# A change to a kernel

A Trainium2 kernel in raw Bass. Each change is traced through the code before it is run; then its result is given, and at the end why.

## The inputs

From the reference program:

~~~python
kernel_name = 'mk_macaron_d1_jaxref_r8_eb19ef'
_drawn_inputs = setup_inputs
def setup_inputs(seed: int=0):
    np.random.seed(seed)
    _w = jnp.asarray
    def _L0_attn_setup():
        import jax, jax.numpy as jnp
        import numpy as np
        B, T, C, H = (4, 256, 128, 16)
        D = C // H
        SCALE = float(np.sqrt(C / H))
        key = jax.random.key(seed)
        ks = jax.random.split(key, 6)
        s = 0.02
        return {'X': jax.random.normal(ks[0], (B, T, C), dtype=jnp.float32), 'Wq': jax.random.normal(ks[1], (C, C), dtype=jnp.float32) * s, 'Wk': jax.random.normal(ks[2], (C, C), dtype=jnp.float32) * s, 'Wv': jax.random.normal(ks[3], (C, C), dtype=jnp.float32) * s, 'Wo': jax.random.normal(ks[4], (C, C), dtype=jnp.float32) * s, 'bo': jax.random.normal(ks[5], (C,), dtype=jnp.float32) * s}
    _L0_attn_in = _L0_attn_setup()
    def _L0_ffn_setup():
        import jax, jax.numpy as jnp
        import numpy as np
        BLOCK = 16
        _GRID = jnp.array([0.0, 0.5, 1.0, 1.5, 2.0, 3.0, 4.0, 6.0], dtype=jnp.float32)
        _MID = jnp.array([0.25, 0.75, 1.25, 1.75, 2.5, 3.5, 5.0], dtype=jnp.float32)
        def fp4_quant_dequant(x):
            shape = x.shape
            xb = x.reshape(shape[:-1] + (shape[-1] // BLOCK, BLOCK))
            scale = jnp.max(jnp.abs(xb), axis=-1, keepdims=True) / 6.0
            scale = jnp.maximum(scale, jnp.float32(1e-12))
            xn = xb / scale
            idx = jnp.searchsorted(_MID, jnp.abs(xn))
            q = _GRID[idx] * jnp.sign(xn) * scale
            return q.reshape(shape)
        def fp4_linear(x, w):
            xq = fp4_quant_dequant(x)
            wq = fp4_quant_dequant(w)
            return jnp.einsum('bsk,nk->bsn', xq, wq)
        key = jax.random.key(seed)
        k1, k2, k3, k4 = jax.random.split(key, 4)
        H, I = (128, 352)
        x = jax.random.normal(k1, (4, 512, H), dtype=jnp.float32)
        w_gate = jax.random.normal(k2, (I, H), dtype=jnp.float32) * 0.02
        w_up = jax.random.normal(k3, (I, H), dtype=jnp.float32) * 0.02
        w_down = jax.random.normal(k4, (H, I), dtype=jnp.float32) * 0.02
        return {'x': x, 'w_gate': w_gate, 'w_up': w_up, 'w_down': w_down}
    _L0_ffn_in = _L0_ffn_setup()
    _d = {'L0_attn_X': _L0_attn_in['X'], 'L0_attn_Wq': _L0_attn_in['Wq'], 'L0_attn_Wk': _L0_attn_in['Wk'], 'L0_attn_Wv': _L0_attn_in['Wv'], 'L0_attn_Wo': _L0_attn_in['Wo'], 'L0_attn_bo': _L0_attn_in['bo'], 'L0_ffn_w_gate': _L0_ffn_in['w_gate'], 'L0_ffn_w_up': _L0_ffn_in['w_up'], 'L0_ffn_w_down': _L0_ffn_in['w_down']}
    _x0 = _d['L0_attn_X']
    _d['L0_attn_X'] = jax.random.normal(jax.random.fold_in(jax.random.key(seed), 1), (16, 256, 128), dtype=_x0.dtype)
    del _x0
    return _d
def setup_inputs(seed=0):
    import zlib
    import numpy as np
    out = dict(_drawn_inputs(seed))
    spreads = {}
    factors = {'L0_attn_Wq': 8.0,
     'L0_attn_Wk': 8.0,
     'L0_attn_Wv': 7.223,
     'L0_attn_Wo': 7.073,
     'L0_ffn_w_gate': 5.66,
     'L0_ffn_w_up': 5.501,
     'L0_ffn_w_down': 5.522}
    for name, (base, spread) in spreads.items():
        noise = np.random.default_rng([zlib.crc32(name.encode()), seed]).standard_normal(out[name].shape)
        drawn = base * np.exp(spread * noise) if base else spread * noise
        out[name] = jnp.asarray(drawn.astype(out[name].dtype))
    for name, factor in factors.items():
        out[name] = (out[name] * factor).astype(out[name].dtype)
    return out
~~~

## The kernel

This version passes the check below. Parts that the changes do not touch are left out, as marked.

~~~python
from contextlib import ExitStack
import numpy as np
import concourse.bass as bass
from concourse import mybir
F32 = mybir.dt.float32
BF16 = mybir.dt.bfloat16
I16 = mybir.dt.int16
ALU = mybir.AluOpType
ACT = mybir.ActivationFunctionType
AX_X = mybir.AxisListType.X
P = 128
T = 256
NT = T // P
H = 16
D = 8
BLOCK = 16
HG = 4
GROUPS = H // HG
# ... lines 19 to 25 stand in the diff
ROWS = SROWS + MASK_ROWS
VW = 32
SLOT = VW // 2
PAIRS = GROUPS // 2
EPS = 1e-5
SCALE_MIN = 1e-12
BELOW_ONE = float(np.float32(1.0) - np.float32(2.0) ** -24)
EXP_BITS = 0x4080
MAGIC_MUL, MAGIC_ADD = 48.0, 80.0
QSTEPS = 8
QEXPS = 6
NORMED = 4
FFN_LAG = {step: lag for lag, steps in enumerate((
    "lnS",
    "lnV lnN",
    "xq xr",
    "xT gu0 h0 gu1 h1",
    "hq hr",
    "",
    "hT0 hT1 dn0 dn1",
)) for step in steps.split()}
FFN_ORDER = "hT0 xT hT1 lnV xq gu0 lnS hq gu1 dn0 xr h0 hr h1 lnN dn1".split()
FFN2_ORDER = "hT0 xT hT1 xq gu0 lnN hq hs gu1 dn0 xr h0 xa hr h1 dn1".split()
FFN2_LAG = {"xa": 0, "hs": FFN_LAG["hr"]}
FFN2_LAG.update({step: max(0, lag - 1) for step, lag in FFN_LAG.items() if step not in ("lnS", "lnV")})
AMAX_AHEAD = 5
WHOLE_BEFORE = 2
FFN_UNROLL = 2
ALONE = FFN_LAG["hq"] - FFN_LAG["xq"]
LAST_ORDER = "hT0 dn0 hT1 dn1".split()
HALF_STEPS = 9
ATT_LAG = {step: lag for lag, steps in enumerate((
    "lnS lnA lnE",
    "lnN bias xT xTc qk c1 split c2",
    "third stack v",
    "",
    "S0 S1 S2 S3 S4 S5 S6 S7 S8 S9 S10 S11",
    "nmS nm ST0 ST1 ST2 ST3 ST4",
    "ST5 ST6 ST7 ST8 ST9 ST10 ST11 AV0 AV1 AV2 AV3 oc0 oc1",
    "oT0 oT1 n0 n1 yT yTc wo wa sS sA sE",
)) for step in steps.split()}
ATT_ORDER = """
nmS ST5 S0 oT0 third  ST6 n0 S1  ST7 nm lnN S2 stack  ST8 S3 oT1 n1 AV0 AV1 bias
ST9 oc0 xT S4  ST10 xTc lnS S5 yT  yTc ST11 lnA S6  ST0 lnE S7 wo qk c1
ST1 wa S8  ST2 split S9 AV2 AV3  ST3 c2 oc1 sS S10 v  ST4 sA S11 sE
""".split()
ATT_UNROLL = 4
PART_TURNS = 2
# ... lines 74 to 79 stand in the diff
NM_BUSY = {0: 8, 1: 5}
FFN_TURN = " ".join(f"f.{step}" for step in FFN_ORDER)
WARM = """
f.hT0 f.xT lnN f.hT1 f.xq f.gu0 xT xTc f.lnV f.gu1 qk c1 third f.hq f.h0 f.h1 lnS lnA split lnE f.xr f.lnS f.dn0 f.hr f.lnN f.dn1 v c2 stack
"""
FIRST_SCORES = """
third f.hT0 f.xT lnN f.hT1 f.xq f.gu0 xT xTc f.gu1 qk c1 f.dn0 f.dn1 f.hq f.h0 f.h1 split f.hr f.xr v c2 stack
"""
FIRST_REST = "f.hT0 f.hT1 f.dn0 f.dn1 f.hq f.hr"
REST_TRANSPOSES = "f.hT0 f.hT1 f.dn0 f.dn1"
REST_SCORES = "S0 S1 S2 lnS S3 f.hT0 S4 lnA S5 f.hT1 S6 lnE S7 f.dn0 S8 f.dn1 S9 S10 S11"
FULL = " ".join(ATT_ORDER)
FFN_TO_ATT = [(13, None, FFN_TURN), (14, 0, WARM), (15, 1, WARM), (16, 2, WARM), (17, 3, WARM), (18, 4, FIRST_SCORES),
              (19, None, FIRST_REST), (20, None, REST_TRANSPOSES), (21, 4, REST_SCORES), (None, 1, "bias"), (None, 2, "bias"),
              (None, 3, "bias"), (None, 4, "bias"), (None, 5, FULL), (None, 6, FULL), (None, 7, FULL)]
LAST_PROBS = "nmS ST5 oT0 n0  ST6 nm f.xq  ST7 oT1  ST8  ST9 n1  ST10  ST11 AV0 yT f.xr"
LAST_RESIDUAL = "f.lnN f.xa  ST0  ST1 AV1 oc0 yTc  ST2 AV2  ST3  ST4 AV3 wo f.xq oc1 wa sS sA sE"
LAST_VALUES = """
ST5  ST6 f.xT  ST7 oT0 n0  ST8  ST9 AV0  ST10  ST11 f.xr f.gu0 AV1 f.gu1 oT1 n1 oc0 yT yTc AV2 AV3 f.h0 wo f.h1 wa oc1
"""
SECOND_GATES = "f.xT f.xq f.gu0 oT0 f.gu1 f.hq n0 f.xr f.h0 f.h1 f.hr f.lnN f.xa"
THIRD_GATES = "f.hs f.xT f.xq f.gu0 oT1 f.gu1 f.hq n1"
THIRD_PRODUCTS = "f.xr f.h0 f.h1 f.hr f.lnN f.xa yT"
FOURTH_GATES = "f.hs f.hT0 f.xT f.hT1 f.xq f.gu0 yTc f.gu1 wo f.dn0 f.hq wa"
FOURTH_PRODUCTS = "f.xr f.h0 sS f.h1 sA sE f.lnN f.xa f.hr f.dn1"
ATT_TO_FFN = [(0, 16, FULL.replace("ST4", "f.lnN f.xa ST4")), (1, 17, FULL.replace("ST4", "f.lnN f.xa ST4")), (None, 18, FULL), (None, 19, FULL),
              (1, 20, LAST_PROBS), (2, 20, LAST_RESIDUAL), (2, 21, LAST_VALUES), (3, 22, SECOND_GATES),
              (4, 22, THIRD_GATES), (None, 21, "sS sA sE"), (4, 22, THIRD_PRODUCTS), (5, 22, FOURTH_GATES), (5, 22, FOURTH_PRODUCTS)]
VECTOR_COPIES = {"oc0": (14, 15), "oc1": (14,), "yTc": (13, 14), "f.xT": (0,)}
WOVEN_THIRDS = 3
BEHIND_EXPS = 12
# ... lines 111 to 113 left out
ATT_BANK = {"oT0": "at0", "oT1": "at0", "yT": "at0", "wo": "at0", "nm": "at1", "xT": "at1", "qk": "at1", "v": "at1"}
# ... lines 115 to 117 left out
SERIES = {k: (k, 0, 1) for k in ("xT", "qk", "v", "nm", "yT", "wo")}
# ... lines 119 to 131 left out
        s, back = (earlier[0], 0) if earlier else (later[0], 1)
        return s, it - back - ATT_LAG[s]
    for back in range(it + 1):
# ... lines 135 to 138 left out
def first(b, n):
    return isinstance(b, int) and b < n
# ... lines 141 to 156 left out
def wait_apart(eng, semaphore, n, passed):
    eng.wait_ge(semaphore, n)
    if not isinstance(n, int):
        eng.sem_inc(passed, 1)
class Pipeline:
    def __init__(self, order, lag, unroll, batches, steps, end=None):
# ... lines 163 to 165 left out
        self.end = end or self.start + (batches - self.start) // unroll * unroll
# ... lines 167 to 181 left out
def all_phases(eng, ffn1, att, ffn2, last, done=0):
# ... lines 183 to 195 left out
        for name in order.split():
            pipeline, it, step = (ffn, ffn_it, name[2:]) if name.startswith("f.") else (att, att_it, name)
            if it is not None and 0 <= it - pipeline.lag[step] < pipeline.batches:
                assert (pipeline is ffn, it, step) not in woven
                woven.add((pipeline is ffn, it, step))
                pipeline.step(step, it, it)
    for pipeline, n in ((ffn, 0), (att, 1)):
        for it in {turn[n] for turn in turns} - {None}:
            for step, lag in pipeline.lag.items():
                assert (pipeline is ffn, it, step) in woven or not 0 <= it - lag < pipeline.batches, (it, step)
def macaron_kernel(nc, X, Wq, Wk, Wv, Wo, bo, Wg, Wu, Wd, out):
    NB, _, C = X.shape
    I = Wg.shape[0]
    KT = -(-I // P)
    KLAST = I - (KT - 1) * P
    SCALE = 1.0 / float(np.sqrt(C / H))
    LNSTEPS = 2 * NT + 1
    N_STORED = 3
    N_LOADED = 3
    assert C == P == H * D and X.shape[1] == T
    x_dram = X.rearrange("b (j p) c -> p b j c", p=P)
    out_dram = out.rearrange("b (j p) c -> p b j c", p=P)
    ctx = ExitStack()
    with ctx:
        def sb(name, shape, dt=F32, home=ctx):
            return home.enter_context(nc.sbuf_tensor(name, shape, dt))
        def sem(name):
            return ctx.enter_context(nc.semaphore(name))
        x_all = sb("x_all", [P, NB, NT, C])
        ident = sb("ident", [P, P])
# ... lines 226 to 232 stand in the diff
        wqkvo = sb("wqkvo", [P, 4, C])
        wqk = sb("wqk", [P, 2, D, H])
        wguT = sb("wguT", [P, 2, I])
        wdT = sb("wdT", [P, KT, C])
        class QuantBuffers:
            def __init__(self, n, m, turns, home=ctx):
                self.m, self.blocks = m, m // BLOCK
                self.amax, self.inv = (sb(f"{n}_{k}", [P, m // BLOCK], F32, home) for k in ("amax", "inv"))
                self.scale = sb(f"{n}_scale", [P, turns, m // BLOCK], F32, home)
                self.normed = sb(f"{n}_normed", [P, m], F32, home)
                self.odd, self.exps, self.magic, self.sum = (
                    sb(f"{n}_{k}", [P, m], BF16, home) for k in ("odd", "exps", "magic", "sum"))
                self.grid = sb(f"{n}_grid", [P, turns, m], BF16, home)
                self.out = sb(f"{n}_out", [P, turns, m], F32, home)
                self.step = sem(f"{n}_step")
                self.magic_ready = sem(f"{n}_magic_ready")
                self.ready = sem(f"{n}_ready")
        class NormBuffers:
            def __init__(self, n, turns, kept=1):
                self.kept = kept
                self.stats, self.mv = sb(f"{n}_stats", [P, NT, 6]), sb(f"{n}_mv", [P, NT, 2])
                self.var_eps, self.rstd = sb(f"{n}_var_eps", [P, NT]), sb(f"{n}_rstd", [P, kept, NT])
                self.mean_neg = sb(f"{n}_mean_neg", [P, NT])
                if turns:
                    self.out = sb(f"{n}_out", [P, turns, NT * C])
                self.shift = sb(f"{n}_shift", [P, kept, NT])
                self.step = sem(f"{n}_step")
                self.rstd_ready = sem(f"{n}_rstd_ready")
                self.mean_neg_ready = sem(f"{n}_mean_neg_ready")
                self.shift_ready = sem(f"{n}_shift_ready")
                self.out_ready = sem(f"{n}_out_ready")
        wn = 3 * KT * P
        weights_only = ExitStack()
        w_raw = sb("w_raw", [P, wn], home=weights_only)
        wn_gu = 2 * KT * P
        wquant = QuantBuffers("w", wn_gu, 1, weights_only)
        dquant = QuantBuffers("wd", wn - wn_gu, 1, weights_only)
        weights_only.close()
        probs = sb("probs", [P, CHUNKS, 512])
        oT = sb("oT", [P, OT_TURNS, PAIRS, T])
        fln = NormBuffers("fln", 2)
        f_sum, f_squares, f_unused = sb("f_sum", [P, NT]), sb("f_squares", [P, NT]), sb("f_unused", [P, 2 * NT, C], BF16)
        xquant = QuantBuffers("xq", NT * C, 2)
        hquant = QuantBuffers("hq", NT * I, 2)
        f_xT = sb("f_xT", [P, 2, T])
        f_silu = sb("f_silu", [P, NT, I])
        f_h = sb("f_h", [P, NT, I])
        f_hT = sb("f_hT", [P, KT, T])
        aln = NormBuffers("aln", 1)
        gln = NormBuffers("gln", 0, NB)
        a_xT = sb("a_xT", [P, XT_TURNS, T])
        qk_rest = sb("qk_rest", [P, 2 * T])
        qk_parts = sb("qk_parts", [P, PART_TURNS, PARTS, 2 * T], BF16)
# ... lines 286 to 298 stand in the diff
        q_dram = nc.dram_tensor("q_parts", (ATT_UNROLL, PARTS, D, H, T), BF16, kind="Internal").ap()
        k_dram = nc.dram_tensor("k_parts", (ATT_UNROLL, 2 * PARTS - 1, D, H, T), BF16, kind="Internal").ap()
        banks = [ctx.enter_context(nc.psum_tensor(f"bank{i}", [P, 512], F32)) for i in range(8)]
        s0, s1, s2, st0, st1, ot0, at0, at1 = banks
        att_ps = {"s0": s0, "s1": s1, "s2": s2, "st0": st0, "st1": st1, "ot0": ot0, "at0": at0, "at1": at1}
        def ffn_pipeline(base, steps):
            if base:
                return Pipeline(FFN2_ORDER, FFN2_LAG, FFN_UNROLL, NB, steps)
            return Pipeline(FFN_ORDER, FFN_LAG, FFN_UNROLL, NB, steps, FFN1_END)
        class FfnBanks:
            def __init__(self, gate, up, xT, hT, dn):
                self.gate, self.up, self.xT, self.hT, self.dn = gate, up, xT, hT, dn
        ffn1_ps = FfnBanks(gate=(s0, s2), up=(s1, st0), xT=st1, hT=at0, dn=ot0)
        ffn2_ps = FfnBanks(gate=(s0, at1), up=(s1, s2), xT=at1, hT=st0, dn=st1)
        X_CHUNKS = [(0, 2), (2, 6), (6, NB)]
        x_loaded = [sem(f"x_loaded{i}") for i in range(len(X_CHUNKS))]
        w_cleared, w_loaded, wd_loaded, wa_loaded, bias_loaded = (
            sem("w_cleared"), sem("w_loaded"), sem("wd_loaded"), sem("wa_loaded"), sem("bias_loaded"))
        v_cleared = sem("v_cleared")
        wqk_ready, consts, ones_ready, ones_stacked = sem("wqk_ready"), sem("consts"), sem("ones_ready"), sem("ones_stacked")
        mask_q_ready, mask_k_ready, masks_stacked = sem("mask_q_ready"), sem("mask_k_ready"), sem("masks_stacked")
        wT_filled, wT_read = sem("wT_filled"), sem("wT_read")
        h_half_ready, x_amax_ready = sem("h_half_ready"), sem("x_amax_ready")
        f_sum_ready, f_squares_ready, f_var_ready = sem("f_sum_ready"), sem("f_squares_ready"), sem("f_var_ready")
        f_xT_filled, f_xT_read = sem("f_xT_filled"), sem("f_xT_read")
        gu_filled = [sem(f"gu{j}_filled") for j in range(NT)]
        silu_ready = [sem(f"gu{j}_silu_ready") for j in range(NT)]
        h_ready = [sem(f"gu{j}_h_ready") for j in range(NT)]
        hT_filled = [sem(f"hT{j}_filled") for j in range(NT)]
        hT_read = [sem(f"hT{j}_read") for j in range(NT)]
        dn_filled, x_ready = sem("dn_filled"), sem("x_ready")
        series = sorted({name for name, _, _ in SERIES.values()})
        filled = {k: sem(f"{k}_filled") for k in series}
# ... lines 332 to 334 left out
        parts_stored, stacks_loaded, bias_added = sem("parts_stored"), sem("stacks_loaded"), sem("bias_added")
        nm_step, nm_loaded, masked, inv_ready = sem("nm_step"), sem("nm_loaded"), sem("masked"), sem("inv_ready")
        stored = sem("stored")
        last_step, last_ready, last_filled, last_x = sem("last_step"), sem("last_ready"), sem("last_filled"), sem("last_x")
        LAST = NB - 1
        last_dn = (st1, ot0)
        def halved(base, b):
            return base and isinstance(b, int) and b == LAST
        def alone(b):
            return isinstance(b, int) and b + ALONE >= NB
        passed_act = sem("passed_act")
        passed_sp, passed_pool, passed_dve, passed_pe = sem("passed_sp"), sem("passed_pool"), sem("passed_dve"), sem("passed_pe")
        CONSTS = 8
        block = ctx.enter_context(nc.Block())
        @block.sync
        def _(sp):
            def load_x(n):
                lo, hi = X_CHUNKS[n]
                sp.dma_start(x_all[:, lo:hi], x_dram[:, lo:hi]).then_inc(x_loaded[n], 16)
            load_x(0)
            raw = w_raw[:, :].rearrange("p (t c) -> p t c", c=P)
            for n, w in ((0, Wg), (KT, Wu)):
                sp.dma_start(raw[:, n:n + KT - 1, :], w[0:(KT - 1) * P, :].rearrange("(t p) c -> p t c", p=P)).then_inc(w_loaded, 16)
                sp.dma_start(raw[0:KLAST, n + KT - 1, :], w[(KT - 1) * P:I, :]).then_inc(w_loaded, 16)
            load_x(1)
            sp.dma_start(w_raw[:, wn_gu:wn_gu + I], Wd).then_inc(wd_loaded, 16)
            load_x(2)
            for n, w in enumerate((Wq, Wk, Wv, Wo)):
                sp.dma_start(wqkvo[:, n, :], w).then_inc(wa_loaded, 16)
            for j in range(NT):
                sp.dma_start(bias2[:, j, :], bo.rearrange("(o c) -> o c", o=1).to_broadcast([P, C])).then_inc(bias_loaded, 16)
            words = v_stack_words.shape[2]
            sp.wait_ge(consts, 7)
            sp.dma_start(v_stack_words, zeros_bf[:, 0:HG, :].rearrange("p h k -> p (h k)").unsqueeze(1)
# ... lines 369 to 375 stand in the diff
                             rows[:, :].unsqueeze(1).to_broadcast([MASK_ROWS, ATT_UNROLL * H, T])).then_inc(masks_stacked, 16)
            def stack(b, s, it):
                wait_apart(sp, parts3_ready, b + 1, passed_sp)
                if not first(b, 1):
                    wait_apart(sp, stacks_loaded, 16 * N_LOADED * b, passed_sp)
                for parts, first_part, n, lo in ((q_dram, 0, PARTS, 0), (k_dram, 0, PARTS, T), (k_dram, PARTS, PARTS - 1, T)):
                    sp.dma_start(parts[s, first_part:first_part + n].rearrange("i d h t -> (d h) i t"),
                                 qk_parts[:, s % PART_TURNS, 0:n, lo:lo + T]).then_inc(parts_stored, 16)
                wait_apart(sp, parts_stored, 16 * N_STORED * (b + 1), passed_sp)
                if not first(b, ATT_UNROLL):
                    wait_apart(sp, filled["ST"], CHUNKS * (b - ATT_UNROLL + 1), passed_sp)
                part = D * H * T
                for stack, parts, apart in ((q_stack, q_dram[s], 0), (k_stack, k_dram[s], part)):
                    turns = bass.AP(parts.tensor, parts.offset, [[H * T, PARTS * D], [apart, PARTS], [1, H * T]])
# ... lines 390 to 397 stand in the diff
                    wait_apart(sp, filled["ST"], CHUNKS * (b - NM_TURNS + 1), passed_sp)
                sp.dma_start(q_stack[QROWS:SROWS, s, :, :], nmT[:, s, :]).then_inc(nm_loaded, 16)
            att = Pipeline(ATT_ORDER, ATT_LAG, ATT_UNROLL, NB, {"stack": stack, "nm": load_nm})
            att.peeled(range(att.start))
            att.loop(sp)
            att.peeled(range(att.end, att.stop))
            with sp.Fori(0, LAST, 1) as b:
                wait_apart(sp, x_ready, b + NB + 1, passed_sp)
                sp.dma_start(out_dram[:, b, :, :], x_all[:, b, :, :]).then_inc(stored, 16)
            for j in range(NT):
                sp.wait_ge(last_x, j + 1)
                sp.dma_start(out_dram[:, LAST, j, :], x_all[:, LAST, j, :]).then_inc(stored, 16)
            sp.wait_ge(stored, 16 * (LAST + NT))
        @block.gpsimd
        def _(pool):
            nc.gpsimd.memset(ones[:, :], 1.0).then_inc(ones_ready, 1)
            nc.gpsimd.memset(half_power[:, :], -0.5).then_inc(consts, 1)
            nc.gpsimd.memset(minus_one[:, :], -1.0).then_inc(consts, 1)
            nc.gpsimd.memset(ident[:, :], 0.0).then_inc(consts, 1)
            nc.gpsimd.memset(ident_bf[:, :], 0.0).then_inc(consts, 1)
            nc.gpsimd.memset(zeros_bf[:, :, :], 0.0).then_inc(consts, 1)
            pool.wait_ge(consts, 5)
            nc.gpsimd.affine_select(out=ident[:, :], in_=ident[:, :], compare_op=ALU.not_equal, fill=1.0,
                                    base=0, pattern=[[-1, P]], channel_multiplier=1).then_inc(consts, 1)
            nc.gpsimd.affine_select(out=ident_bf[:, :], in_=ident_bf[:, :], compare_op=ALU.not_equal, fill=1.0,
                                    base=0, pattern=[[-1, P]], channel_multiplier=1).then_inc(consts, 1)
            def inverse_std(ln, n):
                pool.wait_ge(ln.step, LNSTEPS * (n + 1))
                nc.gpsimd.tensor_tensor(ln.mean_neg[:, :], ln.mv[:, :, 0], minus_one[:, :], ALU.mult).then_inc(ln.mean_neg_ready, 1)
                at = n
# ... lines 428 to 435 left out
            def rescale(q, n, s):
                pool.wait_ge(q.step, QSTEPS * (n + 1))
                nc.gpsimd.tensor_tensor(
                    q.out[:, s, :].rearrange("p (n k) -> p n k", k=BLOCK), q.grid[:, s, :].rearrange("p (n k) -> p n k", k=BLOCK),
                    q.scale[:, s, :].unsqueeze(2).to_broadcast([P, q.blocks, BLOCK]), ALU.mult).then_inc(q.ready, 1)
            def rescale_half(j, s, ready):
                n = hquant.blocks // NT
                nc.gpsimd.tensor_tensor(
                    hquant.out[:, s, I * j:I * j + I].rearrange("p (n k) -> p n k", k=BLOCK),
                    hquant.grid[:, s, I * j:I * j + I].rearrange("p (n k) -> p n k", k=BLOCK),
                    hquant.scale[:, s, n * j:n * j + n].unsqueeze(2).to_broadcast([P, n, BLOCK]), ALU.mult).then_inc(ready, 1)
# ... lines 447 to 492 left out
            def third_parts(b, s, it):
# ... lines 494 to 496 left out
                nc.gpsimd.tensor_tensor(qk_parts[:, s % PART_TURNS, 2, :], qk_rest[:, :], qk_parts[:, s % PART_TURNS, 1, :],
                                        ALU.subtract).then_inc(parts3_ready, 1)
# ... lines 499 to 526 left out
            nc.gpsimd.memset(v_slots(0, ATT_UNROLL)[:, :, :, D:D + 1], 1.0).then_inc(consts, 1)
# ... lines 528 to 536 left out
            all_phases(pool, ffn1, Pipeline(ATT_ORDER, ATT_LAG, ATT_UNROLL, NB, pool_steps), ffn2, {}, 4)
        @block.scalar
        def _(act):
# ... lines 540 to 550 left out
            def ffn(base, ps):
# ... lines 552 to 578 left out
                def down(b, s, it):
                    act.wait_ge(dn_filled, b + base + 1)
                    nc.scalar.copy(x_all[:, b, :, :].rearrange("p j c -> p (j c)"), ps.dn[:, 0:NT * C]).then_inc(x_ready, 1)
                def x_copy(b, s, it):
# ... lines 583 to 587 left out
                    nc.scalar.copy(f_xT[:, s, :], ps.xT[:, 0:T]).then_inc(f_xT_read, 1)
# ... lines 589 to 595 left out
                def h_copy(j):
                    def f(b, s, it):
# ... lines 598 to 601 left out
                        nc.scalar.copy(f_hT[:, 0:KT - 1, cols],
                                       ps.hT[:, 0:(KT - 1) * P].rearrange("p (t c) -> p t c", c=P)).then_inc(hT_read[j], 1)
                        nc.scalar.copy(f_hT[0:KLAST, KT - 1, cols], ps.hT[0:KLAST, (KT - 1) * P:KT * P]).then_inc(hT_read[j], 1)
# ... lines 605 to 610 left out
                    steps.update({f"gu{j}": gate_silu(j), f"hT{j}": h_copy(j)})
                return ffn_pipeline(base, steps)
            def wait_filled(step, b):
                k, n = count(step, b)
                act.wait_ge(filled[k], n)
                return att_ps[ATT_BANK[step]], taken[k]
            def a_norm(b, s, it):
                norm_apply(aln, aln, 0, b, b, (filled["xT"], b) if not first(b, 1) else None)
            def a_x_copy(b, s, it):
                ps, done = wait_filled("xT", b)
                if not first(b, XT_TURNS):
                    act.wait_ge(filled["v"], b - XT_TURNS + 1)
                nc.scalar.copy(a_xT[:, s % XT_TURNS, :], ps[:, 0:T]).then_inc(done, 1)
            def first_parts(b, s, it):
                ps, _ = wait_filled("qk", b)
                if not first(b, PART_TURNS):
                    act.wait_ge(parts_stored, 16 * N_STORED * (b - PART_TURNS + 1))
                nc.scalar.copy(qk_parts[:, s % PART_TURNS, 0, :], ps[:, :]).then_inc(parts1_ready, 1)
            def second_parts(b, s, it):
                act.wait_ge(taken["qk"], b + 1)
                nc.scalar.copy(qk_parts[:, s % PART_TURNS, 1, :], qk_rest[:, :]).then_inc(parts2_ready, 1)
            def v_copy(b, s, it):
                ps, done = wait_filled("v", b)
                if first(b, 1):
                    act.wait_ge(consts, CONSTS)
                if not first(b, ATT_UNROLL):
                    act.wait_ge(filled["AV"], GROUPS * (b - ATT_UNROLL + 1))
                nc.scalar.copy(v_slots(s, 1)[:, :, :, 0:D],
                               ps[:, 0:T].rearrange("p (j h d) -> p j h d", j=NT, d=D)).then_inc(done, 1)
            def nm_copy(b, s, it):
# ... lines 641 to 647 stand in the diff
                    ps, done = wait_filled(f"ST{c}", b)
                    if in_tail(c, b):
                        ps = att_ps[TAIL_BANKS[TAIL.index((b, c))]]
                    if not first(b, 1):
                        act.wait_ge(filled["AV"], GROUPS * (b - 1) + g + 1)
                    nc.scalar.activation(probs[:, c, :], ps[:, :], ACT.Exp, scale=SCALE).then_inc(done, 1)
                return f
            def o_copy(pair):
                def f(b, s, it):
                    if copied_by_vector(f"oc{pair}", b):
                        return
                    act.wait_ge(filled["AV"], GROUPS * b + 2 * pair + 2)
                    if not first(b, OT_TURNS):
                        act.wait_ge(filled["oT"], NT * (b - OT_TURNS + 1))
                    nc.scalar.copy(oT[:, s % OT_TURNS, pair, :], att_ps[AV_BANK][:, 0:T]).then_inc(taken["AV"], 1)
                return f
            def y_copy(b, s, it):
                if copied_by_vector("yTc", b):
                    return
                ps, done = wait_filled("yT", b)
                if not first(b, 1):
                    act.wait_ge(filled["wo"], b)
                nc.scalar.copy(yT[:, :], ps[:, 0:T]).then_inc(done, 1)
            ffn1, ffn2 = ffn(0, ffn1_ps), ffn(NB, ffn2_ps)
            act.wait_ge(consts, 1)
            nc.scalar.activation(f_silu[:, 0, 0:NT], half_power[:, :], ACT.Silu)
            ffn1.peeled([0, 1, 2])
            act.wait_ge(wT_filled, 1)
            for n in range(2):
                nc.scalar.copy(wguT[:, n, :], banks[n][:, 0:I]).then_inc(wT_read, 1)
# ... lines 678 to 681 left out
            steps = {"lnN": a_norm, "xTc": a_x_copy, "c1": first_parts, "c2": second_parts, "v": v_copy, "nm": nm_copy, "yTc": y_copy}
            steps.update({f"ST{c}": exp(c) for c in range(CHUNKS)})
            steps.update({f"oc{pair}": o_copy(pair) for pair in range(PAIRS)})
            def last_copy(j):
                def f():
                    act.wait_ge(last_filled, j + 1)
                    nc.scalar.copy(x_all[:, LAST, j, :], last_dn[j][:, 0:C]).then_inc(last_x, 1)
# ... lines 689 to 691 left out
            all_phases(act, ffn1, Pipeline(ATT_ORDER, ATT_LAG, ATT_UNROLL, NB, steps), ffn2, last, 5)
        @block.vector
        def _(dve):
# ... lines 695 to 697 left out
            def quantise(*jobs, x_with_amax=None):
# ... lines 699 to 702 left out
                for q, s, n, src, released, ready in jobs:
                    if q is not x_with_amax:
                        for source in ready:
                            dve.wait_ge(*source)
                        nc.vector.tensor_reduce(q.amax[:, :], blocks(q, src), AX_X, ALU.max, apply_absolute_value=True).then_inc(q.step, 1)
# ... lines 708 to 719 left out
                for q, s, n, src, released, ready in jobs:
                    wait(q, n, 3)
                    nc.vector.scalar_tensor_tensor(out=blocks(q, q.normed[:, :]), in0=blocks(q, src), scalar=BELOW_ONE,
                                                   in1=q.inv[:, :].unsqueeze(2).to_broadcast([P, q.blocks, BLOCK]),
                                                   op0=ALU.mult, op1=ALU.mult).then_inc(q.step, 1)
                for q, s, n, src, released, ready in jobs:
                    wait(q, n, 4)
                    upper = q.normed[:, :].bitcast(I16).rearrange("p (n two) -> p n two", two=2)[:, :, 1]
                    nc.vector.tensor_scalar(q.odd[:, :].bitcast(I16), upper, 1, None, ALU.bitwise_or).then_inc(q.step, 1)
# ... lines 729 to 732 left out
            def round_fp4(*jobs, magic_here=()):
# ... lines 734 to 740 left out
                for q, s, n in jobs:
                    dve.wait_ge(q.step, QSTEPS * n + QEXPS + 1)
                    nc.vector.tensor_tensor(q.grid[:, s, :], q.sum[:, :], q.magic[:, :], ALU.subtract).then_inc(q.step, 1)
# ... lines 744 to 763 left out
            def round_weights(q, x_job):
                round_fp4(x_job, (q, 0, 0), magic_here=(xquant,))
                dve.wait_ge(q.step, QSTEPS)
                nc.vector.tensor_tensor(q.out[:, 0, :].rearrange("p (n k) -> p n k", k=BLOCK),
                                        q.grid[:, 0, :].rearrange("p (n k) -> p n k", k=BLOCK),
                                        q.scale[:, 0, :].unsqueeze(2).to_broadcast([P, q.blocks, BLOCK]), ALU.mult).then_inc(q.ready, 1)
            def quantise_half(j, s):
# ... lines 771 to 775 left out
                nc.vector.tensor_reduce(q.amax[:, blk], blocks(f_h[:, j, :]), AX_X, ALU.max, apply_absolute_value=True).then_inc(last_step, 1)
# ... lines 777 to 783 left out
                nc.vector.scalar_tensor_tensor(out=blocks(q.normed[:, cols]), in0=blocks(f_h[:, j, :]), scalar=BELOW_ONE,
                                               in1=q.inv[:, blk].unsqueeze(2).to_broadcast([P, n, BLOCK]),
                                               op0=ALU.mult, op1=ALU.mult).then_inc(last_step, 1)
                dve.wait_ge(last_step, done + 4)
                upper = q.normed[:, cols].bitcast(I16).rearrange("p (n two) -> p n two", two=2)[:, :, 1]
                nc.vector.tensor_scalar(q.odd[:, cols].bitcast(I16), upper, 1, None, ALU.bitwise_or).then_inc(last_step, 1)
# ... lines 790 to 797 left out
                nc.vector.tensor_tensor(q.grid[:, s, cols], q.sum[:, cols], q.magic[:, cols], ALU.subtract).then_inc(last_step, 1)
            def ffn(base, ps):
# ... lines 800 to 843 left out
                        nc.vector.tensor_tensor(f_h[:, j, :], f_silu[:, j, :], ps.up[j][:, 0:I], ALU.mult).then_inc(h_ready[j], 1)
                    return f
                def x_copy(b, s, it):
                    if base and copied_by_vector("f.xT", b):
                        dve.wait_ge(f_xT_filled, b + base + 1)
                        dve.wait_ge(gu_filled[NT - 1], b + base - 1)
                        nc.vector.tensor_copy(f_xT[:, s, :], ps.xT[:, 0:T]).then_inc(f_xT_read, 1)
                def x_amax(b, s, it):
                    if first(b, AMAX_AHEAD):
                        return
                    dve.wait_ge(fln.out_ready, NT * (b + base + 1))
                    nc.vector.tensor_reduce(xquant.amax[:, :], fln.out[:, s, :].rearrange("p (n k) -> p n k", k=BLOCK), AX_X, ALU.max,
                                            apply_absolute_value=True).then_inc(x_amax_ready, 1)
                steps = {"xq": quantise_x, "xr": round_x, "hq": quantise_both, "hr": round_both, "xT": x_copy}
                steps.update({f"h{j}": gate_up(j) for j in range(NT)})
                if base:
                    steps["xa"] = x_amax
                return ffn_pipeline(base, steps)
            def wait_filled(step, b):
                k, n = count(step, b)
                dve.wait_ge(filled[k], n)
                return att_ps[ATT_BANK[step]], taken[k]
            def a_stats(b, s, it):
                dve.wait_ge(x_ready, b + 1)
                norm_stats(aln, b, b)
            def rest(b, s, it):
                dve.wait_ge(parts1_ready, b + 1)
                if not first(b, 1):
                    dve.wait_ge(parts3_ready, b)
                nc.vector.tensor_tensor(qk_rest[:, :], att_ps[ATT_BANK["qk"]][:, :], qk_parts[:, s % PART_TURNS, 0, :],
                                        ALU.subtract).then_inc(taken["qk"], 1)
# ... lines 875 to 897 stand in the diff
                    v = ps[:, 0:H * SLOT].rearrange("p (h w) -> p h w", w=SLOT)
                    if not first(b, 1):
                        dve.wait_ge(filled["yT"], b)
                    nc.vector.reciprocal(row_inv[:, j, :], v[:, :, D]).then_inc(inv_ready, 1)
                    dve.wait_ge(inv_ready, NT * b + j + 1)
                    nc.vector.tensor_tensor(y[:, j, :].rearrange("p (h d) -> p h d", d=D), v[:, :, 0:D],
                                            row_inv[:, j, :].unsqueeze(2).to_broadcast([P, H, D]), ALU.mult).then_inc(done, 1)
                return f
            def wo_add(b, s, it):
                ps, done = wait_filled("wo", b)
                dve.wait_ge(bias_added, b + 1)
                xb = x_all[:, b, :, :].rearrange("p j c -> p (j c)")
                nc.vector.tensor_tensor(xb, ps[:, 0:NT * C], xb, ALU.add).then_inc(done, 1)
            def o_copy(pair):
                def f(b, s, it):
                    if copied_by_vector(f"oc{pair}", b):
                        dve.wait_ge(filled["AV"], GROUPS * b + 2 * pair + 2)
                        dve.wait_ge(filled["oT"], NT * (b - OT_TURNS + 1))
                        nc.vector.tensor_copy(oT[:, s % OT_TURNS, pair, :], att_ps[AV_BANK][:, 0:T]).then_inc(taken["AV"], 1)
                return f
            def y_copy(b, s, it):
                if copied_by_vector("yTc", b):
                    ps, done = wait_filled("yT", b)
                    dve.wait_ge(filled["wo"], b)
                    nc.vector.tensor_copy(yT[:, :], ps[:, 0:T]).then_inc(done, 1)
            def out_stats(b, s, it):
                wait_apart(dve, taken["wo"], b + 1, passed_dve)
                norm_stats(gln, b, b)
            ffn1, ffn2 = ffn(0, ffn1_ps), ffn(NB, ffn2_ps)
            steps = {"sS": out_stats, "sA": lambda b, s, it: norm_aggregate(gln, b),
# ... lines 928 to 932 left out
            all_phases(dve, ffn1, Pipeline(ATT_ORDER, ATT_LAG, ATT_UNROLL, NB, steps), ffn2, {})
        @block.tensor
        def _(pe):
            def keep_busy(bank, times):
                for _ in range(times):
                    nc.tensor.matmul(bank[:, :], zeros_bf[:, 0, :], zeros_bf[:, :, :].rearrange("p h k -> p (h k)"), start=True, stop=True)
# ... lines 939 to 956 left out
            def ffn(base, ps):
                def x_transpose(b, s, it):
                    n = b + base
                    if base:
                        if first(b, 1):
                            pe.wait_ge(taken["nm"], NB)
# ... lines 963 to 1036 left out
            def bank_for(step, b, it):
# ... lines 1038 to 1048 left out
                return att_ps[ATT_BANK[step]], filled[SERIES[step][0]]
# ... lines 1050 to 1054 left out
                last.then_inc(done, 1)
            def qk(b, s, it):
                ps, done = bank_for("qk", b, it)
                if first(b, 1):
                    pe.wait_ge(wqk_ready, 4)
                pe.wait_ge(taken["xT"], b + 1)
                for n in range(2):
                    last = nc.tensor.matmul(ps[:, T * n:T * n + T], wqk[:, n].rearrange("c d h -> c (d h)"), a_xT[:, s % XT_TURNS, :], start=True, stop=True)
                last.then_inc(done, 1)
            def v(b, s, it):
                ps, done = bank_for("v", b, it)
                pe.wait_ge(taken["xT"], b + 1)
                for j in range(NT):
                    last = nc.tensor.matmul(ps[:, C * j:C * j + C], a_xT[:, s % XT_TURNS, P * j:P * j + P], wqkvo[:, 2, :], start=True, stop=True)
                last.then_inc(done, 1)
            def scores(c):
                j, h0, n = (0, 4 * c, 4) if c < 4 else (1, 2 * (c - 4), 2)
                keys = P * (j + 1)
                def f(b, s, it):
                    ps, done = bank_for(f"S{c}", b, it)
                    if c == 0 and first(b, 1):
                        pe.wait_ge(ones_stacked, 16)
                        pe.wait_ge(masks_stacked, 16 * 2)
                    if c == 0:
                        pe.wait_ge(stacks_loaded, 16 * N_LOADED * (b + 1))
                    for h in range(n):
                        last = nc.tensor.matmul(ps[:, keys * h:keys * h + keys], q_stack[0:ROWS, s, h0 + h, P * j:P * j + P],
                                                k_stack[0:ROWS, s, h0 + h, 0:keys], start=True, stop=True)
                    last.then_inc(done, 1)
                return f
            def nm_transpose(b, s, it):
# ... lines 1086 to 1095 stand in the diff
                def f(b, s, it):
                    if in_tail(c, b):
                        bank = TAIL_BANKS[TAIL.index((b, c))]
                        name, n = scores_taken_before(bank, b, c)
                        pe.wait_ge(taken[name], n)
                        ps, done = att_ps[bank], filled["ST"]
                    else:
                        ps, done = bank_for(f"ST{c}", b, it)
                    if c == 0:
                        pe.wait_ge(nm_loaded, 16 * (b + 1))
                    heads, k0, q0 = (range(2 * r, 2 * r + 2), 0, 0) if r < 2 else (range(HG), P, P)
                    w = T - q0
                    for n, h in enumerate(heads):
                        last = nc.tensor.matmul(ps[:, w * n:w * n + w], k_stack[0:SROWS, s, HG * g + h, k0:k0 + P],
                                                q_stack[0:SROWS, s, HG * g + h, q0:T], start=True, stop=True)
                    last.then_inc(done, 1)
                return f
            def attend(g):
                pair, half = g // 2, g % 2
                def window(s, j, i):
                    head = 2 * HG * pair + 2 * i + half
                    at = VW * head + (0 if half else SLOT)
                    return v_stack[:, s, j, at:at + VW]
                def f(b, s, it):
                    ps = att_ps[AV_BANK]
                    if half == 0:
                        if g == 0 and first(b, 1):
                            pe.wait_ge(x_ready, NB)
                        else:
                            pe.wait_ge(taken["AV"], PAIRS * b + pair)
                    if g == 0:
# ... lines 1127 to 1137 left out
                    last.then_inc(filled["AV"], 1)
# ... lines 1139 to 1159 left out
            steps = {"xT": a_x_transpose, "qk": qk, "v": v, "nm": nm_transpose, "yT": y_transpose, "wo": wo}
# ... lines 1161 to 1167 left out
            all_phases(pe, ffn1, Pipeline(ATT_ORDER, ATT_LAG, ATT_UNROLL, NB, steps), ffn2, last, 5)
# ... lines 1169 to 1186 left out
~~~

## The check

Each version is built for the chip and then run in the instruction-level simulator with its race detector on. The run must end, and the outputs must be finite and agree with the reference within bounds. A version can fail by a data race, a semaphore race, a deadlock, NaN or inf, wrong values, a read of memory that it has not written, or a refusal by the build. The simulator fills memory that was never written with NaN and refuses most reads of bytes that still belong to an earlier tile. The race detector takes semaphore waits and drains, with what follows from them, as order. Queue order serves between TensorE's matmuls and transposes, except in the row-tile case below; on another engine it does not order a compute instruction's write after an earlier compute instruction's read, whatever the distance. It also counts as data races, when nothing orders them, two engines on one PSUM bank and 32-partition quadrant, reads included; two matmuls from different row tiles of one tiling mode into one bank and quadrant; and two Pool instructions in which different Q7 cores both read or both write the same 16 partitions, the cores being counted from each operand's start partition. A wait on an engine's compute instruction covers its earlier compute instructions. Most reads of SBUF or PSUM bytes last written under another tensor's name are refused, padding included.

## Change 1, to the kernel above

~~~diff
--- before.py
+++ after.py
@@ -19,7 +19,8 @@
 CHUNKS = 3 * GROUPS
 PARTS = 3
 QROWS = PARTS * PARTS * D
-SROWS = QROWS + PARTS
+NM_PARTS = 2
+SROWS = QROWS + NM_PARTS
 MASK_RUN = 5
 MASK_ROWS = -(-T // MASK_RUN)
 MASK_POWER = 25
@@ -74,6 +75,7 @@
 OT_TURNS = 2
 XT_TURNS = 2
 NM_TURNS = ATT_UNROLL - 1
+NM_BUFFERS = 2
 FFN1_END = 13
 WEIGHTS_BUSY = 13
 X_BUSY = ({2: 10, 11: 6, 12: 6, 13: 3, 14: 3, 15: 3}, {1: 14, 2: 8, 3: 6})
@@ -226,7 +228,7 @@
         ident_bf = sb("ident_bf", [P, P], BF16)
         zeros_bf = sb("zeros_bf", [P, HG, P], BF16)
         mask_q, mask_k = sb("mask_q", [MASK_ROWS, T], BF16), sb("mask_k", [MASK_ROWS, T], BF16)
-        ones = sb("ones", [PARTS, T], BF16)
+        ones = sb("ones", [NM_PARTS, T], BF16)
         half_power = sb("half_power", [P, NT])
         minus_one = sb("minus_one", [P, NT])
         bias2 = sb("bias2", [P, NT, C])
@@ -286,13 +288,13 @@
         q_stack = sb("q_stack", [P, ATT_UNROLL, H, T], BF16)
         k_stack = sb("k_stack", [P, ATT_UNROLL, H, T], BF16)
         v_stack = sb("v_stack", [P, ATT_UNROLL, NT, H * VW])
-        nm = sb("nm", [P, NT, H])
-        nm_rest = sb("nm_rest", [P, NT, H])
-        nm_parts = sb("nm_parts", [P, NT, PARTS, H], BF16)
-        nmT = sb("nmT", [PARTS * H, ATT_UNROLL, T], BF16)
+        nm = sb("nm", [P, NM_BUFFERS, NT, H])
+        nmT = sb("nmT", [NM_PARTS * H, ATT_UNROLL, T], BF16)
         row_inv = sb("row_inv", [P, NT, H])
         y = sb("y", [P, NT, C])
         yT = sb("yT", [P, T])
+        def nm_halves(s):
+            return nm[:, s % NM_BUFFERS].bitcast(BF16).rearrange("p j (h two) -> p j h two", two=2)
         def v_slots(s, n):
             return v_stack[:, s:s + n].rearrange("p s j (h w) -> p (s j) h w", w=VW)[:, :, :, SLOT:VW]
         v_stack_words = v_stack[:, :, :, :].rearrange("p s j w -> p (s j w)").bitcast(BF16).rearrange("p (n w) -> p n w", w=HG * P)
@@ -369,7 +371,7 @@
                          .to_broadcast([P, v_stack_words.shape[1], words])).then_inc(v_cleared, 16)
             sp.wait_ge(ones_ready, 1)
             sp.dma_start(k_stack[QROWS:SROWS, :, :, :].rearrange("p s h t -> p (s h) t"),
-                         ones[:, :].unsqueeze(1).to_broadcast([PARTS, ATT_UNROLL * H, T])).then_inc(ones_stacked, 16)
+                         ones[:, :].unsqueeze(1).to_broadcast([NM_PARTS, ATT_UNROLL * H, T])).then_inc(ones_stacked, 16)
             for stack, rows, ready, steps in ((q_stack, mask_q, mask_q_ready, MASK_RUN + 1), (k_stack, mask_k, mask_k_ready, MASK_RUN + 2)):
                 sp.wait_ge(ready, steps)
                 sp.dma_start(stack[SROWS:ROWS, :, :, :].rearrange("p s h t -> p (s h) t"),
@@ -390,8 +392,8 @@
                     sp.dma_start(stack[0:QROWS, s], turns).then_inc(stacks_loaded, 16)
                 width = HG * P
                 sp.dma_start(q_stack[QROWS:SROWS, s].rearrange("p h t -> p (h t)").rearrange("p (n w) -> p n w", w=width),
-                             zeros_bf[0:PARTS].rearrange("p h k -> p (h k)").unsqueeze(1)
-                             .to_broadcast([PARTS, H * T // width, width])).then_inc(stacks_loaded, 16)
+                             zeros_bf[0:NM_PARTS].rearrange("p h k -> p (h k)").unsqueeze(1)
+                             .to_broadcast([NM_PARTS, H * T // width, width])).then_inc(stacks_loaded, 16)
             def load_nm(b, s, it):
                 wait_apart(sp, taken["nm"], b + 1, passed_sp)
                 if not first(b, NM_TURNS):
@@ -641,7 +643,7 @@
                 ps, done = wait_filled("nm", b)
                 if not first(b, NM_TURNS):
                     act.wait_ge(nm_loaded, 16 * (b - NM_TURNS + 1))
-                nc.scalar.copy(nmT[:, s, :], ps[0:PARTS * H, 0:P].bitcast(BF16)).then_inc(done, 1)
+                nc.scalar.copy(nmT[:, s, :], ps[0:NM_PARTS * H, 0:P].bitcast(BF16)).then_inc(done, 1)
             def exp(c):
                 g = c // 3
                 def f(b, s, it):
@@ -875,23 +877,16 @@
             def row_max(c):
                 def f(b, s, it):
                     ps, done = wait_filled(f"S{c}", b)
-                    if c == 0 and not first(b, 1):
-                        dve.wait_ge(nm_step, 4 * (b - 1) + 2)
+                    if c == 0 and not first(b, NM_BUFFERS):
+                        dve.wait_ge(filled["nm"], b - NM_BUFFERS + 1)
                     j, h0, n = (0, 4 * c, 4) if c < 4 else (1, 2 * (c - 4), 2)
-                    nc.vector.tensor_reduce(nm[:, j, h0:h0 + n], ps[:, :].rearrange("p (h k) -> p h k", h=n), AX_X,
+                    nc.vector.tensor_reduce(nm[:, s % NM_BUFFERS, j, h0:h0 + n], ps[:, :].rearrange("p (h k) -> p h k", h=n), AX_X,
                                             ALU.max, negate=True).then_inc(done, 1)
                 return f
             def split_max(b, s, it):
                 dve.wait_ge(taken["S"], CHUNKS * (b + 1))
-                if not first(b, 1):
-                    dve.wait_ge(filled["nm"], b)
-                nc.vector.tensor_copy(nm_parts[:, :, 0, :], nm[:, :, :]).then_inc(nm_step, 1)
-                dve.wait_ge(nm_step, 4 * b + 1)
-                nc.vector.tensor_tensor(nm_rest[:, :, :], nm[:, :, :], nm_parts[:, :, 0, :], ALU.subtract).then_inc(nm_step, 1)
-                dve.wait_ge(nm_step, 4 * b + 2)
-                nc.vector.tensor_copy(nm_parts[:, :, 1, :], nm_rest[:, :, :]).then_inc(nm_step, 1)
-                dve.wait_ge(nm_step, 4 * b + 3)
-                nc.vector.tensor_tensor(nm_parts[:, :, 2, :], nm_rest[:, :, :], nm_parts[:, :, 1, :], ALU.subtract).then_inc(nm_step, 1)
+                halves = nm_halves(s)
+                nc.vector.tensor_tensor(halves[:, :, :, 0], nm[:, s % NM_BUFFERS, :, :], halves[:, :, :, 1], ALU.subtract).then_inc(nm_step, 1)
             def normalise(j):
                 def f(b, s, it):
                     ps, done = wait_filled(f"oT{j}", b)
@@ -1086,10 +1081,10 @@
                 ps, done = bank_for("nm", b, it)
                 if isinstance(b, int):
                     keep_busy(ps, NM_BUSY.get(b, 0))
-                wait_apart(pe, nm_step, 4 * (b + 1), passed_pe)
-                o = ps[0:PARTS * H, 0:P].bitcast(BF16)
+                wait_apart(pe, nm_step, b + 1, passed_pe)
+                o = ps[0:NM_PARTS * H, 0:P].bitcast(BF16)
                 for j in range(NT):
-                    last = nc.tensor.transpose(o[:, P * j:P * j + P], nm_parts[:, j, :, :].rearrange("p i h -> p (i h)"), ident_bf[:, :])
+                    last = nc.tensor.transpose(o[:, P * j:P * j + P], nm_halves(s)[:, j].rearrange("p h i -> p i h"), ident_bf[:, :])
                 last.then_inc(done, 1)
             def scores_T(c):
                 g, r = c // 3, c % 3
~~~

### Trace

1. The hunks in order.
   - `NM_PARTS = 2`; `SROWS = QROWS + NM_PARTS`.
   - `NM_BUFFERS = 2`.
   - `ones` shrinks to `[2, T]`.
   - `nm` becomes `[P, 2, NT, H]`; `nm_rest` and `nm_parts` go; `nmT` gets 32 partitions; `nm_halves` is a bf16 view of `nm`.
   - The ones DMA and the zero DMA into the stacks shrink to 2 partitions.
   - The ScalarE copy of the transposed maxima reads 32 PSUM partitions.
   - `row_max` writes `nm[:, s % 2]` and waits on `filled["nm"]` instead of `nm_step`.
   - `split_max` becomes one subtract, in place over the low halves.
   - `nm_transpose` waits for `nm_step >= b + 1` and reads a strided three-dimensional view.

2. Rows of the stacks. `QROWS = 3*3*8 = 72`, `SROWS = 74`, `MASK_ROWS = ceil(256/5) = 52`, `ROWS = 126`, within 128. Are all 126 rows written before the `S` matmuls?
   - Rows 0–71 come from the `turns` DMAs.
   - Rows 72–73 of `q_stack` come from the zero DMA (`zeros_bf[0:NM_PARTS]`, 8 runs of 512 = 4096 = H*T), and of `k_stack` from the ones DMA.
   - Rows 74–125 come from the mask DMA, which writes `stack[SROWS:ROWS]`.

   There are still three increments per batch on `stacks_loaded`, so `N_LOADED = 3` agrees. The `ST` matmuls take 0:74. The row layout is consistent.

3. The number format. `nm_halves(s)` takes `[P, NT, 16]` fp32 to `[P, NT, 32]` bf16, split as `(h two)`. Index 1 is the upper half, as in the kernel's own `upper = ...[:, :, 1]`. The upper half of an fp32, read as bf16, is the value truncated, so `nm - halves[..., 1]` is the truncated remainder, exact in fp32 and rounded once to bf16. Relative to `nm` the error is about 2^-7 * 2^-9 = 2^-16. Does that show in the outputs? The offset is the same for every key of one row, and the row sum comes from the ones column of `v_stack` through `v[:, :, D]`, so numerator and denominator carry the same factor. It cancels in `normalise`; only overflow protection rests on the offset, and 2^-16 relative does not hurt that.

4. The in-place subtract: does the write destroy an input not yet read? `in0` element k occupies bytes 4k to 4k+3, `in1` bytes 4k+2 and 4k+3, and the output bytes 4k and 4k+1. Output k touches only input k. The Trainium skill's VectorE page warns about overlapping operands when the two-port mode streams two halves, but gives `tensor_tensor` no such mode. Its 2x_1P mode needs every tensor at 16 bits, and `in0` is fp32. So elements run one at a time in order and each is consumed before its own low half lands. Both inputs start at partition 0, so the different-quadrant hang is not reached. The bf16 output starts at even bytes in SBUF, which is legal.

5. Is `nm` fully written before the subtract? Chunks 0–3 write j=0 with heads 0–3, 4–7, 8–11, 12–15; chunks 4–11 write j=1, two heads each, 16 in all. `dve.wait_ge(taken["S"], CHUNKS * (b + 1))` waits for all 12 completions, VectorE's own included, which covers the same-engine read after write. The bytes keep one tensor name through the bitcast.

6. Does the transpose see both halves? It waits `nm_step >= b + 1`, and `nm_step` now rises once per batch: b=0 needs 1, b=7 needs 8, b=15 needs 16. The increment sits on the subtract, and that instruction itself waited for the reductions, so the high halves are covered too. The removed self-waits `4 * b + 1`, `+ 2`, `+ 3` guarded `nm_parts` and `nm_rest`, which no longer exist. Every printed wait on `nm_step` uses the new count; left-out lines cannot be checked for another.

7. Buffer reuse. `row_max(0)` for b writes buffer b%2, last read by the transpose of b-2. The wait is `filled["nm"] >= b - 1`.
   - b=0 and b=1 skip it on fresh buffers.
   - b=2 waits for 1, which is batch 0's transpose.
   - b=9 waits for 8, batch 7.
   - b=15 waits for 14, batch 13.

   `SERIES` gives one increment per batch on the second transpose, and TensorE order covers the first. Chunks 1–11 follow chunk 0 in the VectorE queue, behind the same wait. Is the write after the subtract of b-2 ordered too? That transpose waited for the subtract, so yes, transitively. The old wait `filled["nm"] >= b` in `split_max` protected `nm_parts`, now replaced by this one.

8. Could the new wait deadlock? `nmS` and `nm` have lag 5 and `S0` lag 4. At turn `it`, `S0` serves b = it-4 and needs the transpose of it-6, which TensorE issues in turn it-1. That transpose needs `nmS` of it-6, on VectorE in turn it-1, at the head of the order. Both lie earlier in their queues. The first scores come in `REST_SCORES` at turn 4 (b=0), and in the next full turn b=1 also skips the wait. The tail turns only drain later lags. No cycle appears.

9. The transpose operand. `nm_halves(s)[:, j].rearrange("p h i -> p i h")` is `[128, 2, 16]`, steps 1 and 2 elements, partition dim 0. The steps cannot merge into one, so it stays three-dimensional where the old operand was flat. Does the hardware take it? The skill's SBUF page describes an operand as a start address with step/num pairs in up to four dimensions, only the partition dim being restricted. The output has 2*16 = 32 partitions by 128 columns. A builder check on a flat operand is not shown; this is the main residual doubt.

10. PSUM and `nmT`. `o` is `[32, 256]` bf16, one quadrant of `at1`. Each transpose writes 128 unit-step 2-byte elements at even starts, so the pairs are aligned words. Row order is i*16+h, and the unchanged DMA from `nmT[:, s, :]` to `q_stack[72:74, s, :, :]` reads 32 x 256 as 2 x 16 x 256: low halves in row 72, high in row 73, both multiplied by ones. Their sum is `nm`. The copy `ps[0:32, 0:128].bitcast(BF16)` matches `[32, 256]`, and its `nm_loaded` wait is unchanged.

11. Weighing. Counts, reuse, row layout and numerics all close. The riskiest new access is the chunk-0 reduction into a buffer that an earlier transpose reads; `dve.wait_ge(filled["nm"], b - NM_BUFFERS + 1)` closes it. The second is the in-place subtract, closed by step 4. What remains is a possible refusal of the three-dimensional transpose operand, with no printed line that supports one. The forecast is a pass.

Verdict before the run: it passes the check (chance of passing: 83 in 100).

### Result

The version was refused by the build.

~~~text
AssertionError: matmul: the stationary operand (lhsT) lowers to [[128, 128], [1, 2], [2, 16]], which must be a [K, M] pattern with exactly one free dimension (got 3 dims including the partition dim); slice or rearrange lhsT so its free dims merge (the compiler back end: "RHS AP can only have one free dimension")
  line 187, in all_phases: weave(ffn1, att, FFN_TO_ATT)
  line 203, in weave: pipeline.step(step, it, it)
  line 173, in step: self.steps[name](b, (turn - self.lag[name]) % self.unroll, it)
  line 1087, in nm_transpose: last = nc.tensor.transpose(o[:, P * j:P * j + P], nm_halves(s)[:, j].rearrange("p h i -> p i h"), ident_bf[:, :])
~~~

## Trying a fix

Step 9 named this risk: its steps 1 and 2 are the message's [1, 2] and [2, 16] at line 1087. One free dimension in part-then-head order is needed; writing remainders to upper halves of H further words gives step 2, count 32, leaving the nmT DMA and counts alone.

~~~diff
--- before.py
+++ after.py
@@ -289,5 +289,5 @@
         k_stack = sb("k_stack", [P, ATT_UNROLL, H, T], BF16)
         v_stack = sb("v_stack", [P, ATT_UNROLL, NT, H * VW])
-        nm = sb("nm", [P, NM_BUFFERS, NT, H])
+        nm = sb("nm", [P, NM_BUFFERS, NT, NM_PARTS * H])
         nmT = sb("nmT", [NM_PARTS * H, ATT_UNROLL, T], BF16)
         row_inv = sb("row_inv", [P, NT, H])
@@ -887,5 +887,5 @@
                 dve.wait_ge(taken["S"], CHUNKS * (b + 1))
                 halves = nm_halves(s)
-                nc.vector.tensor_tensor(halves[:, :, :, 0], nm[:, s % NM_BUFFERS, :, :], halves[:, :, :, 1], ALU.subtract).then_inc(nm_step, 1)
+                nc.vector.tensor_tensor(halves[:, :, H:NM_PARTS * H, 1], nm[:, s % NM_BUFFERS, :, 0:H], halves[:, :, 0:H, 1], ALU.subtract).then_inc(nm_step, 1)
             def normalise(j):
                 def f(b, s, it):
@@ -1085,5 +1085,5 @@
                 o = ps[0:NM_PARTS * H, 0:P].bitcast(BF16)
                 for j in range(NT):
-                    last = nc.tensor.transpose(o[:, P * j:P * j + P], nm_halves(s)[:, j].rearrange("p h i -> p i h"), ident_bf[:, :])
+                    last = nc.tensor.transpose(o[:, P * j:P * j + P], nm_halves(s)[:, j, :, 1], ident_bf[:, :])
                 last.then_inc(done, 1)
             def scores_T(c):
~~~

The stationary operand becomes 32 columns at step 2: sixteen truncated maxima, then sixteen remainders. The 32 x 256 image still splits into 2 x 16 x 256, now high row first, with the same sum. The lower halves of the new words stay unwritten but are never read. `nm` grows by 256 bytes per partition; the chunk-0 wait also guards the remainders. A second fault hidden behind the refusal is the main risk, and a smaller one than the chance of passing. Chance of passing: 85 in 100.

The patched version passed the check.

The pass confirms that one free dim of step 2 and count 32 is accepted, and that the lines which the patch kept hold no further fault that the check finds. The in-place subtract of step 4 went untested, as the patch replaces it, and the version was not run on a chip. The patch cures the fault with no wait or count altered. It gives up the in-place subtract: `nm` takes 512 bytes per partition, against 448 for the three old buffers. No other printed place needs the same repair.

## Why change 1 failed

The rule comes from the message: without a DoubleRow `perf_mode`, the stationary operand of a TensorE matmul or transpose must lower to a `[K, M]` pattern with exactly one free dimension. Two free dims merge only if the outer step equals the inner step times the inner count, here 2 * 16 = 32. Before the change, `nm_parts[:, j, :, :].rearrange("p i h -> p (i h)")` lay contiguous and merged to 48 columns.

On a chip. The build refuses this version, so no program exists and nothing reaches a chip.

The trace in hindsight. Step 9 found the right operand, and rightly saw that "The steps cannot merge into one", then judged it by the skill's general SBUF rule of start address and step/num pairs. That rule describes how an operand is encoded and restricts its partition dim; a stationary operand must also meet the build's narrower rule of one free dim. The step did admit that a builder check was not shown, and step 11 ranked the refusal only as a residual doubt.

Step 11 also claims "no printed line that supports one", yet the printed code gave a warning: the removed line flattened with `"p i h -> p (i h)"`, and the stationary operand in `qk` is flattened too, `wqk[:, n].rearrange("c d h -> c (d h)")`. The new rearrange dropped that grouping.

Steps 2 and 7 hold on a recount: 74 and 126 rows, and waits of b - 1 on `filled["nm"]`. The patched version keeps both.

To carry over. When a change gives a TensorE transpose or matmul a strided view as its stationary operand, write out the step and count of each free dim and check that they merge into one; a legal partition dim is not enough.
